# Graph attention layer followed by a top-two routed low-rank expert feed-forward

A Trainium2 kernel in Tile, and a series of changes to it. Each change is traced through the code, then its result is given.

The kernel works on pairs of graphs: pass q of `for q in range(NQ + 2)` runs, for q below NQ, the seven block products of `project(q)` on the tensor engine, and the tasks in eight gaps, placed before each product and after the last, carry the attention, normalisation, routing and feed-forward of earlier pairs. The products accumulate in the two two-bank slots of `ps_w`, which `down_dense` also uses, all other matmuls use the four one-bank slots of `ps_m`, and the vector and scalar engines move the results to SBUF. SBUF is divided into `const`, `work` and `small`, where tiles of one tag share a fixed number of slots. The framework derives the semaphores from the recorded reads and writes, and a slot passes to the next tile of its tag only when every access to the previous one is complete.

## The inputs

The reference program's inputs, by name, type and shape:

~~~text
x: float32 [128, 128, 1024]
adj: int32 [128, 128, 128]
L0_gnn_W: float32 [1, 1024, 1024]
L0_gnn_a: float32 [1, 16, 128, 1]
L0_ffn_router_w: float32 [8, 1024]
L0_ffn_lora_down: float32 [8, 16, 1024]
L0_ffn_lora_up: float32 [8, 1024, 16]
~~~

## The kernel

This version passes the check below.

~~~python
from contextlib import ExitStack
import concourse.bass as bass
import concourse.tile as tile
from concourse import mybir
from concourse.masks import make_identity
from concourse._compat import with_exitstack
F32 = mybir.dt.float32
F32R = mybir.dt.float32r
BF16 = mybir.dt.bfloat16
I32 = mybir.dt.int32
U32 = mybir.dt.uint32
U16 = mybir.dt.uint16
AF = mybir.ActivationFunctionType
ALU = mybir.AluOpType
AX = mybir.AxisListType
NEG_INF = -9000000000000000.0
NO_ENTRY = -3.0e38
ALPHA = 0.2
EPS = 1e-5
TINY = 1e-30
@with_exitstack
def adj_ffn_kernel(
    ctx: ExitStack,
    tc: tile.TileContext,
    x: bass.AP,
    x_t: bass.AP,
    adj: bass.AP,
    adj_t: bass.AP,
    w: bass.AP,
    w_t: bass.AP,
    a_t: bass.AP,
    router_c: bass.AP,
    down_t: bass.AP,
    router_t: bass.AP,
    up_t: bass.AP,
    out: bass.AP,
):
    nc = tc.nc
    B, N, D = x.shape
    P = 128
    KC = D // P
    KH = KC // 2
    F = 64
    H = D // F
    ER = up_t.shape[0]
    E = router_t.shape[1]
    R = ER // E
    TOP = 2
    GR = TOP * R
    HALF = 512
    NH = D // HALF
    HPH = HALF // F
    CPH = HALF // P
    NG, _, G, _ = adj.shape
    RP = P // G
    RD = D // RP
    QC = HALF // 2
    HPQ = QC // F
    QE = QC + HPQ
    assert N == P and ER == P and E == 8 and G == 4 and G * GR == P
    const = ctx.enter_context(tc.tile_pool(name="const", bufs=1))
    work = ctx.enter_context(tc.tile_pool(name="work", bufs=2))
    small = ctx.enter_context(tc.tile_pool(name="small", bufs=3))
    ps_w = ctx.enter_context(tc.tile_pool(name="ps_w", bufs=2, space=bass.MemoryType.PSUM))
    ps_m = ctx.enter_context(tc.tile_pool(name="ps_m", bufs=4, space=bass.MemoryType.PSUM))
    ctx.enter_context(tc.manual_schedule(engines={
        mybir.EngineType.PE, mybir.EngineType.DVE, mybir.EngineType.Activation,
        mybir.EngineType.Pool, mybir.EngineType.SP}))
    X, XT, MV, RSTD, WH, SC, PARTS, PH, SUMS, ATT, TT, ACC = ({} for _ in range(12))
    GRP = {}
    dram = ctx.enter_context(tc.tile_pool(name="dram", bufs=1, space=bass.MemoryType.DRAM))
    table = dram.tile([E * P, KC * R], F32, name="table")
    router_table = dram.tile([P, E * KC], F32, name="router_table")
    B11, B21, B22, T1, T2, T3, NT4 = range(7)
    w_sb = const.tile([P, 7, KH, 2, QE], F32, name="w_sb")
    BLOCK = [[B11, B21], [T1, B22]]
    MAIN, SCORES = slice(0, QC), slice(QC, QE)
    def in_two(t):
        return t.rearrange("p (j c) -> p j c", j=2)
    def load_x(q):
        for i in (2 * q, 2 * q + 1):
            X[i] = work.tile([P, D], F32, tag="x", name="xn", bufs=10)
            nc.sync.dma_start(X[i], x[i])
    def load_xt(q):
        XT[q] = work.tile([P, 2, KC, P], F32, tag="xt", name="xt")
        for t in range(2):
            nc.sync.dma_start(XT[q][:, t], x_t[2 * q + t])
    def load_adj(g):
        adj_i = work.tile([P, G, N], I32, tag="adj_i", name="adj_i", bufs=1)
        nc.sync.dma_start(adj_i, adj[g])
        adj_f = work.tile([P, G, N], F32R, tag="adj_f", name="adj_f")
        nc.gpsimd.dma_start(adj_f, adj_t[g])
        GRP[g] = {"adj_i": adj_i, "adj_f": adj_f}
    def w_at(h, k):
        return w_sb[:, BLOCK[h][k // KH], k % KH]
    a_cols = small.tile([P, 2, KC], F32, tag="a_cols", name="a_cols", bufs=1)
    nc.scalar.dma_start(a_cols, a_t)
    xt = XT[0] = work.tile([P, 2, KC, P], F32, tag="xt", name="xt")
    nc.sync.dma_start(xt[:, 0, 0:KH], x_t[0, :, 0:KH])
    for k in range(0, KH, 2):
        nc.sync.dma_start(w_sb[:, B11, k:k + 2], w[:, 0, k:k + 2])
    nc.sync.dma_start(w_sb[:, B21], w[:, 1])
    nc.sync.dma_start(xt[:, 0, KH:KC], x_t[0, :, KH:KC])
    nc.sync.dma_start(xt[:, 1], x_t[1])
    for i, b in ((2, B22), (3, T1)):
        nc.sync.dma_start(w_sb[:, b], w[:, i])
    for i in range(2):
        X[i] = work.tile([P, D], F32, tag="x", name="xn", bufs=10)
    nc.sync.dma_start(X[0], x[0])
    wt_sb = work.tile([P, KH, D], F32, tag="y_t", name="wt_sb", bufs=1)
    wt_at = [wt_sb[:, c] for c in range(KH)]
    wt_at += [work.tile([P, D], F32, tag="x", name="wt", bufs=10) for _ in range(KH)]
    nc.sync.dma_start(wt_sb, w_t[:, 0:KH])
    for c in range(KH, KC):
        nc.sync.dma_start(wt_at[c], w_t[:, c])
    nc.sync.dma_start(X[1], x[1])
    first_s3 = work.tile([P, 2, KH, P], F32, tag="x", name="first_s3", bufs=10)[:, 0]
    scratch = work.tile([P, D], F32, tag="x", name="scratch", bufs=10)
    router_sb = const.tile([P, E, RD], F32, name="router_sb")
    router_k = small.tile([P, E, KC], F32, tag="router_k", name="router_k", bufs=1)
    down_sb = work.tile([P, G * TOP, R, KC], F32, tag="down", name="down_sb", bufs=1)
    def load_experts():
        nc.sync.dma_start(router_sb, router_t)
        nc.sync.dma_start(router_k, router_c)
        nc.sync.dma_start(down_sb, down_t)
    mean_of, sum_of = (work.tile([P, P], F32, tag="dn", name=n) for n in ("mean_of", "sum_of"))
    nc.vector.memset(mean_of, 1.0 / D)
    nc.vector.memset(sum_of, 1.0 / 32)
    def stay_busy(n, of):
        idle = ps_m.tile([P, P], F32, tag="pm", name="idle")
        for _ in range(n):
            nc.tensor.matmul(idle, of, of, start=True, stop=True)
    stay_busy(9, mean_of)
    ident = const.tile([P, P], F32, name="ident")
    make_identity(nc, ident)
    half_pow = const.tile([P, 1], F32, name="half_pow")
    nc.vector.memset(half_pow, -0.5)
    fold = small.tile([P, H], F32, tag="fold", name="fold", bufs=1)
    nc.vector.tensor_reduce(fold, ident.rearrange("p (t h) -> p h t", t=KH)[:, 0:H], AX.X, ALU.add)
    ones = const.tile([P, P], F32, name="ones")
    nc.vector.memset(ones, 1.0)
    of_graph = const.tile([P, G], F32, name="of_graph")
    nc.vector.tensor_reduce(of_graph, ident.rearrange("p (g r) -> p g r", g=G), AX.X, ALU.add)
    slot = const.tile([P, G * TOP], F32, name="slot")
    nc.vector.tensor_reduce(slot, ident.rearrange("p (j r) -> p j r", r=R), AX.X, ALU.add)
    order = const.tile([P, E], F32, name="order")
    for e in range(E):
        nc.vector.memset(order[:, e:e + 1], float(E - e))
    own_order = const.tile([P, 1], F32, name="own_order")
    at_slot = small.tile([P, G * TOP], F32, tag="own", name="at_slot", bufs=2)
    nc.vector.tensor_tensor(at_slot, slot, order, ALU.mult)
    nc.vector.tensor_reduce(own_order, at_slot, AX.X, ALU.add)
    a_two = work.tile([P, KC, 32], F32, tag="up", name="a_two", bufs=1)
    w_mean, ROWS = [], []
    def place_a():
        nc.vector.memset(a_two, 0.0)
        for half in range(2):
            for f in range(2):
                rows, chunks = slice(f * F, (f + 1) * F), slice(half * KH, (half + 1) * KH)
                nc.vector.tensor_tensor(a_two[rows, chunks, 2 * half + f],
                                        a_cols[rows, 0, chunks], a_cols[rows, 1, chunks], ALU.add)
    def fourths(*parts):
        sizes = [rows[0].free_size() for rows in parts]
        pc = ps_m.tile([P, HALF], F32, tag="pm", name="pc")[:, 0:sum(sizes)]
        at = 0
        for rows, n in zip(parts, sizes):
            for u in range(2):
                for c in range(KH):
                    nc.tensor.matmul(pc[c * 32:(c + 1) * 32, at:at + n], mean_of[:, 0:32],
                                     rows[u * KH + c], start=(u == 0), stop=(u == 1),
                                     tile_position=(0, c * 32))
            at += n
        part = work.tile([P, HALF], F32, tag="hp", name="part")[:, 0:at]
        nc.scalar.copy(part, pc)
        return part
    def partial_means(h):
        return fourths([w_at(h, k)[:, :, MAIN] for k in range(KC)])
    def column_means(part):
        pc = ps_m.tile([P, HALF], F32, tag="pm", name="w_mean")
        nc.tensor.matmul(pc, sum_of, part, start=True, stop=True)
        w_mean.append(in_two(pc))
    def center_block(h, b):
        part = w_sb[:, b, :, :, MAIN]
        nc.vector.tensor_tensor(part, part, w_mean[h][:, None].to_broadcast(part.shape),
                                ALU.subtract)
    def score_rows(n, half):
        if half == 0:
            ROWS.append(ps_m.tile([P, HALF], F32, tag="pm", name="rows"))
        for t in range(KH):
            c = half * KH + t
            nc.tensor.matmul(ROWS[n][t * 32:(t + 1) * 32], a_two[:, c],
                             wt_at[c][:, n * HALF:(n + 1) * HALF],
                             start=(half == 0), stop=(half == 1), tile_position=(0, t * 32))
    def center_rows():
        rows = ROWS
        sums = small.tile([P, NH], F32, tag="sums", name="sums", bufs=1)
        for n in range(NH):
            nc.vector.tensor_reduce(sums[:, n:n + 1], rows[n], AX.X, ALU.add)
        less = small.tile([P, 1], F32, tag="less", name="less", bufs=1)
        nc.vector.tensor_tensor(less, sums[:, 0:1], sums[:, 1:2], ALU.add)
        nc.vector.tensor_scalar(less, less, -1.0 / D, None, op0=ALU.mult)
        turned = work.tile([P, NH, HALF], F32, tag="tt", name="score_rows")
        for n in range(NH):
            nc.scalar.activation(turned[:, n], rows[n], AF.Identity, bias=less)
        return turned
    def turn_rows(turned):
        for u in range(2):
            pt = ps_m.tile([P, KH, P], F32, tag="pm", name="cols")
            for k in range(KH):
                nc.tensor.transpose(pt[:, k], turned[:, u, k * P:(k + 1) * P], ident)
            for half in range(2):
                nc.scalar.copy(
                    a_two[:, u * KH:(u + 1) * KH, half * HPH:(half + 1) * HPH].rearrange(
                        "p k (t f) -> p k t f", f=2),
                    pt.rearrange("p k (t r) -> p k t r", t=KH)[:, :, :, 2 * half:2 * half + 2])
    def score_columns():
        def own(u, h):
            return a_two[:, u * KH:(u + 1) * KH, h * HPH:(h + 1) * HPH].rearrange(
                "p k (j c) -> p k j c", j=2)
        of = {b: w_sb[:, b, :, :, SCORES] for b in range(7)}
        b11, b21, b22, b12 = own(0, 0), own(1, 0), own(1, 1), own(0, 1)
        nc.gpsimd.tensor_copy(of[B11], b11)
        nc.gpsimd.tensor_tensor(of[T3], b22, b12, ALU.subtract)
        nc.gpsimd.tensor_tensor(of[T2], of[T3], b11, ALU.add)
        nc.gpsimd.tensor_copy(of[B21], b21)
        nc.gpsimd.tensor_tensor(of[T1], b22, of[T2], ALU.subtract)
        nc.gpsimd.tensor_copy(of[B22], b22)
        nc.gpsimd.tensor_tensor(of[NT4], b21, of[T2], ALU.subtract)
    def first_scores():
        ps = ps_m.tile([P, HALF], F32, tag="pm", name="ps")[:, 0:2 * P]
        for u in range(2):
            for c in range(KH):
                k = u * KH + c
                nc.tensor.matmul(ps[c * 32:(c + 1) * 32], a_two[:, k], xt[:, :, k],
                                 start=(u == 0), stop=(u == 1), tile_position=(0, c * 32))
        part = work.tile([P, 2, P], F32, tag="hp", name="part")
        nc.scalar.copy(part, ps.rearrange("p (t n) -> p t n", t=2))
        return part
    def turn_scores(part):
        ps = ps_m.tile([P, HALF], F32, tag="pm", name="ps")
        for t in range(2):
            nc.tensor.matmul(ps[:, t * H:(t + 1) * H], part[:, t], fold, start=True, stop=True)
        SC[0] = small.tile([P, 2, H], F32, tag="sc0", name="sc0", bufs=1)
        nc.scalar.copy(SC[0], ps[:, 0:2 * H].rearrange("p (t h) -> p t h", t=2))
    def table_parts():
        return fourths([down_sb.rearrange("p e r k -> p k (e r)")[:, k] for k in range(KC)])
    def router_sums():
        sums = small.tile([P, E], F32, tag="sums", name="sums", bufs=1)
        nc.vector.tensor_reduce(sums, router_sb, AX.X, ALU.add)
        return sums
    down_row = up_row = None
    def experts(part, sums):
        nonlocal down_row, up_row
        pr = ps_m.tile([P, HALF], F32, tag="pm", name="pr")
        nc.tensor.matmul(pr[:, 0:ER], sum_of, part, start=True, stop=True)
        nc.tensor.matmul(pr[:, ER:ER + E], mean_of, sums, start=True, stop=True)
        nc.vector.scalar_tensor_tensor(
            router_sb, pr[:, ER:ER + E, None].to_broadcast([P, E, RD]), -1.0 / G, router_sb,
            op0=ALU.mult, op1=ALU.add)
        nc.vector.scalar_tensor_tensor(
            router_k, pr[:, ER:ER + E, None].to_broadcast([P, E, KC]), -1.0 / G, router_k,
            op0=ALU.mult, op1=ALU.add)
        nc.sync.dma_start(router_table, router_k.rearrange("p e k -> p (e k)"))
        down = down_sb.rearrange("p e r k -> p (e r) k")
        nc.vector.tensor_tensor(down, down, pr[:, 0:ER, None].to_broadcast([P, ER, KC]),
                                ALU.subtract)
        nc.sync.dma_start(table.rearrange("(e p) c -> p e c", p=P),
                          down_sb.rearrange("p e r k -> p e (r k)"))
        rows = work.tile([P, P], I32, tag="hp", name="rows")
        nc.gpsimd.iota(rows, pattern=[[0, G * TOP], [1, R]], base=E * R, channel_multiplier=0)
        at_r = work.tile([P, P], F32, tag="hp", name="at_r")
        nc.vector.tensor_tensor(at_r, rows, ident, ALU.mult)
        up_row = const.tile([P, 1], F32, name="up_row")
        nc.vector.tensor_reduce(up_row, at_r, AX.X, ALU.add)
        row = small.tile([P, 1], I32, tag="row", name="row", bufs=1)
        nc.gpsimd.iota(row, pattern=[[0, 1]], base=E * P, channel_multiplier=1)
        down_row = const.tile([P, 1], F32, name="down_row")
        nc.vector.tensor_copy(down_row, row)
    def stats(i, mv):
        st = small.tile([P, NH, 6], F32, tag="stats", name="stats")
        for h in range(NH):
            nc.vector.bn_stats(st[:, h, :], X[i][:, h * HALF:(h + 1) * HALF])
        nc.vector.bn_aggr(mv[:, i % 2], st)
    def rstd_of(dst, var):
        nc.gpsimd.tensor_scalar(dst, var, EPS, None, op0=ALU.add)
        nc.gpsimd.tensor_tensor(dst, dst, half_pow.to_broadcast([P, 2]), ALU.pow)
    def first_stats(i):
        q = i // 2
        if i % 2 == 0:
            MV[q] = small.tile([P, 2, 2], F32, tag="mv", name="mv")
        stats(i, MV[q])
        if i % 2:
            RSTD[q] = small.tile([P, 2], F32, tag="rstd", name="rstd")
            rstd_of(RSTD[q], MV.pop(q)[:, :, 1])
    def sums_of(i):
        q, t = divmod(i, 2)
        if t == 0:
            MV[q] = small.tile([P, 2, 6], F32, tag="row_sums", name="row_sums", bufs=2)
        mv = MV[q][:, t]
        for h in range(NH):
            nc.scalar.activation(scratch[:, h * HALF:(h + 1) * HALF],
                                 X[i][:, h * HALF:(h + 1) * HALF], AF.Identity,
                                 accum_out=mv[:, h:h + 1])
        nc.gpsimd.tensor_tensor(mv[:, 2:3], mv[:, 0:1], mv[:, 1:2], ALU.add)
        nc.gpsimd.tensor_scalar(mv[:, 3:4], mv[:, 2:3], -1.0 / D, None, op0=ALU.mult)
    def less():
        got = small.tile([P, 3], F32, tag="less", name="less", bufs=1)
        nc.gpsimd.tensor_scalar(got, MV[0][:, 0, 0:3], -1.0, None, op0=ALU.mult)
        return got
    def squares_of(q):
        for t in range(2):
            mv = MV[q][:, t]
            nc.scalar.activation(scratch, X[2 * q + t], AF.Square, bias=mv[:, 3:4],
                                 accum_out=mv[:, 4:5])
        RSTD[q] = small.tile([P, 2], F32, tag="rstd", name="rstd")
        nc.gpsimd.tensor_scalar(RSTD[q], MV.pop(q)[:, :, 4], 1.0 / D, EPS, op0=ALU.mult,
                                op1=ALU.add)
        nc.gpsimd.tensor_tensor(RSTD[q], RSTD[q], half_pow.to_broadcast([P, 2]), ALU.pow)
    def pair_sums(q):
        xt = XT[q]
        a11, a12 = xt[:, 0, 0:KH], xt[:, 0, KH:KC]
        a21, a22 = xt[:, 1, 0:KH], xt[:, 1, KH:KC]
        s1, s2, s4 = (work.tile([P, KH, P], F32, tag=n, name=n, bufs=b)
                      for n, b in (("s1", 1), ("s2", 1), ("s4", 2)))
        nc.gpsimd.tensor_tensor(s1, a21, a22, ALU.add)
        nc.gpsimd.tensor_tensor(s2, s1, a11, ALU.subtract)
        s3 = a21 if q else first_s3
        nc.gpsimd.tensor_tensor(s3, a11, a21, ALU.subtract)
        nc.gpsimd.tensor_tensor(s4, a12, s2, ALU.subtract)
        SUMS[q] = (s1, s2, s3, s4)
    def group_adj(g):
        st = GRP[g]
        nz = work.tile([P, G, N], F32, tag="hp", name="nz")
        nc.vector.tensor_scalar(nz, st["adj_i"], 0.0, None, op0=ALU.not_equal)
        n = small.tile([P, 2, G], F32, tag="n", name="n")
        nc.vector.tensor_reduce(n[:, 0], nz, AX.X, ALU.add)
        nc.gpsimd.tensor_scalar(n[:, 1], n[:, 0], -1.0, float(N), op0=ALU.mult, op1=ALU.add)
        full = small.tile([P, G], F32, tag="full", name="full")
        nc.gpsimd.tensor_scalar(full, n[:, 1], 0.0, NO_ENTRY, op0=ALU.is_equal, op1=ALU.mult)
        neg = small.tile([P, G], F32, tag="negv", name="negv")
        nc.gpsimd.tensor_scalar(neg, full, NEG_INF, None, op0=ALU.min)
        st.update(n=n, neg=neg)
    def project(q):
        xt = XT.pop(q)
        a11, a12, a22 = xt[:, 0, 0:KH], xt[:, 0, KH:KC], xt[:, 1, KH:KC]
        s1, s2, s3, s4 = SUMS.pop(q)
        wh = WH[q] = work.tile([P, 3, 2, QE], F32, tag="wh", name="wh", bufs=1)
        if q:
            SC[q] = small.tile([P, 2, HPQ], F32, tag="sc", name="sc")
        PARTS[q] = work.tile([P, 2, 2 * NH, HALF], F32R, tag="parts", name="parts", bufs=1)
        cols = slice(0, QE) if q else MAIN
        def bank():
            return ps_w.tile([P, 2, HALF], F32, tag="pw", name="pw")
        def product(dst, first, lhs, rhs, half_way=None):
            order = [(j, k) for j in range(2) for k in range(KH)]
            if q == 0:
                order.sort(key=lambda at: at[1])
            for at, (j, k) in enumerate(order):
                if half_way and at == KH:
                    half_way()
                nc.tensor.matmul(dst[:, j, cols], lhs[:, k, :], w_sb[:, rhs, k, j, cols],
                                 start=(first and k == 0), stop=(k == KH - 1),
                                 skip_group_check=not first)
        def read(dst, src, plus):
            nc.vector.tensor_tensor(dst[:, :, cols], src[:, :, cols], plus[:, :, cols], ALU.add)
        p1 = work.tile([P, 2, QE], F32, tag="p1", name="p1", bufs=1)
        WH["p1"] = p1
        banks = {}
        def to(name):
            if name not in banks:
                banks[name] = bank()
                return banks[name], True
            return banks[name], False
        def product_1():
            product(*to("x"), a11, B11)
            nc.scalar.copy(p1[:, :, cols], banks["x"][:, :, cols])
        def product_2():
            product(*to("x"), a12, B21, None if q else keep("", column_means, "part 0")[0])
            WH[q, 0] = banks["x"]
            if q:
                high(q, 0)
                nc.scalar.copy(SC[q], banks["x"][:, :, SCORES])
        def product_6():
            product(*to("y"), s2, T2)
            read(wh[:, 1], banks["y"], p1)
        def product_5():
            product(*to("y"), s1, T1)
            read(wh[:, 2], banks["y"], p1)
            if q == 0:
                read(wh[:, 2], banks["z"], wh[:, 2])
        def product_7():
            product(*to("z"), s3, T3, None if q else keep("", column_means, "part 1")[0])
            if q:
                read(wh[:, 2], banks["z"], wh[:, 2])
        def product_3():
            product(*to("y"), s4, B22)
            read(wh[:, 0], banks["y"], p1)
        def product_4():
            product(*to("z"), a22, NT4, None if q else keep("scores", first_scores)[0])
            read(wh[:, 1], banks["z"], wh[:, 1])
        for step in ((product_1, product_6, product_2, product_5, product_7, product_3, product_4)
                     if q else
                     (product_1, product_2, product_7, product_6, product_5, product_3, product_4)):
            step()
            yield
    def of_block(q, b):
        wh = WH[q][:, b - 1] if b else WH[q, 0]
        return wh[:, :, MAIN], RSTD[q][:, b // 2:b // 2 + 1]
    def high(q, b):
        block, rstd = of_block(q, b)
        nc.scalar.mul(in_two(PARTS[q][:, 0, b]), block, rstd)
    def low(q, b):
        block, rstd = of_block(q, b)
        nc.vector.scalar_tensor_tensor(in_two(PARTS[q][:, 1, b]), block, rstd,
                                       in_two(PARTS[q][:, 0, b].bitcast(F32)),
                                       op0=ALU.mult, op1=ALU.subtract)
    def attention_weights(q):
        g, first = divmod(2 * q, G)
        st = GRP[g]
        shape = [P, 2, H]
        pair = slice(first, first + 2)
        neg = st["neg"][:, pair, None].to_broadcast(shape)
        rstd = RSTD[q]
        e = small.tile(shape, F32, tag="e", name="e", bufs=2)
        blocks = e.rearrange("p t (h j c) -> p (t h) j c", h=NH, j=2)
        sc = SC.pop(q)
        for dst, raw in (((blocks[:, 1:], WH[q][:, :, :, SCORES]), (blocks[:, 0], sc)) if q
                         else ((e, sc),)):
            nc.vector.scalar_tensor_tensor(dst, raw, ALPHA, raw, op0=ALU.mult, op1=ALU.max)
        nc.vector.tensor_mul(e, e, rstd[:, :, None].to_broadcast(shape))
        m = small.tile(shape, F32, tag="m", name="m", bufs=2)
        nc.vector.tensor_tensor(m, e, neg, ALU.max)
        p = small.tile([P, 2, 2, H], F32, tag="p", name="p", bufs=2)
        nc.vector.tensor_tensor(p[:, 0], e, m, ALU.subtract)
        nc.vector.tensor_tensor(p[:, 1], neg, m, ALU.subtract)
        nc.scalar.activation(p, p, AF.Exp)
        low(q, 2)
        z = small.tile([P, 2, 2, H], F32, tag="z", name="z", bufs=2)
        nc.vector.tensor_mul(z, p, st["n"][:, :, pair, None].to_broadcast(z.shape))
        den = small.tile(shape, F32, tag="den", name="den", bufs=2)
        nc.vector.scalar_tensor_tensor(den, z[:, 0], TINY, z[:, 1], op0=ALU.add, op1=ALU.add)
        nc.vector.reciprocal(den, den)
        ATT[q] = small.tile(shape, F32, tag="att", name="att")
        nc.vector.tensor_mul(ATT[q], p[:, 0], den)
    def attend(i):
        g, t = divmod(i, G)
        q = i // 2
        PH[i] = [ps_m.tile([P, HALF], F32, tag="pm", name="ph") for _ in range(NH)]
        for h in range(NH):
            for s in range(2):
                nc.tensor.matmul(PH[i][h], GRP[g]["adj_f"][:, t, :], PARTS[q][:, s, NH * (i % 2) + h],
                                 start=(s == 0), stop=(s == 1))
    def update(i):
        att = ATT[i // 2]
        xt = X[i]
        hp = work.tile([P, D], F32, tag="hp", name="hp")
        for h, ph in enumerate(PH.pop(i)):
            nc.vector.tensor_tensor(
                hp[:, h * HALF:(h + 1) * HALF].rearrange("p (h f) -> p h f", f=F),
                ph.rearrange("p (h f) -> p h f", f=F),
                att[:, i % 2, h * HPH:(h + 1) * HPH, None].to_broadcast([P, HPH, F]),
                ALU.mult,
            )
        ex = work.tile([P, D], F32, tag="ex", name="ex", bufs=1)
        nc.scalar.activation(ex, hp, AF.Exp)
        nc.vector.scalar_tensor_tensor(xt, hp, 0.0, xt, op0=ALU.max, op1=ALU.add)
        q, t = divmod(i, 2)
        if t == 0:
            ACC[q] = small.tile([P, 3, 2], F32, tag="acc", name="acc", bufs=2)
        acc = ACC[q][:, :, t:t + 1]
        nc.vector.scalar_tensor_tensor(xt, ex, 1.0, xt, op0=ALU.min, op1=ALU.add,
                                       accum_out=acc[:, 0])
        nc.vector.tensor_scalar(acc[:, 1], acc[:, 0], -1.0 / D, None, op0=ALU.mult)
    def squares(i):
        acc, t = ACC[i // 2], i % 2
        unread = work.tile([P, D], BF16, tag="unread", name="unread", bufs=1)
        nc.scalar.activation(unread, X[i], AF.Square, bias=acc[:, 1, t:t + 1],
                             accum_out=acc[:, 2, t:t + 1])
    def second_stats(q):
        g, first = divmod(2 * q, G)
        st = GRP[g]
        if first == 0:
            for n in ("rstd", "mul", "off"):
                st[n] = small.tile([P, G], F32, tag=n + "2", name=n + "2")
        rstd, mul, off = (st[n][:, first:first + 2] for n in ("rstd", "mul", "off"))
        acc = ACC.pop(q)
        nc.gpsimd.tensor_scalar(rstd, acc[:, 2], 1.0 / D, EPS, op0=ALU.mult, op1=ALU.add)
        nc.gpsimd.tensor_tensor(rstd, rstd, half_pow.to_broadcast([P, 2]), ALU.pow)
        if first:
            row_devs(g)
        nc.gpsimd.tensor_scalar(mul, rstd, 1.0, None, op0=ALU.add)
        nc.gpsimd.tensor_tensor(off, acc[:, 1], rstd, ALU.mult)
        nc.gpsimd.tensor_scalar(off, off, -1.0, None, op0=ALU.add)
    def y_of(i):
        g, t = divmod(i, G)
        if t == 0:
            GRP[g]["y_t"] = work.tile([P, KC, G * P], F32, tag="y_t", name="y_t", bufs=1)
        return GRP[g]["y_t"][:, :, t * P:(t + 1) * P]
    def turn(i):
        halves = work.tile([P, 2, D], U16, tag="hp", name="halves")
        nc.scalar.copy(halves, X[i].bitcast(U16).rearrange("p (d s) -> p s d", s=2))
        TT[i] = work.tile([P, 2 * KC, P], U16, tag="tt", name="tt")
        nc.sync.dma_start(TT[i], halves.rearrange("p s d -> p (s d)"), transpose=True)
    def rejoin(i):
        nc.scalar.copy(y_of(i).bitcast(U16).rearrange("p k (n s) -> p s k n", s=2),
                       TT.pop(i).rearrange("p (s k) n -> p s k n", s=2))
    def turn_at_end(i):
        TT[i] = [ps_m.tile([P, CPH, P], F32, tag="pm", name="pt") for _ in range(NH)]
        for h, pt in enumerate(TT[i]):
            for c in range(CPH):
                k = h * CPH + c
                nc.tensor.transpose(pt[:, c, :], X[i][:, k * P:(k + 1) * P], ident)
    def keep_turned(i):
        y = y_of(i)
        for h, pt in enumerate(TT.pop(i)):
            (nc.vector.tensor_copy if h and i == B - 1 else nc.scalar.copy)(
                y[:, h * CPH:(h + 1) * CPH], pt)
    def join(i):
        g, t = divmod(i, G)
        nc.scalar.activation(X[i], X[i], AF.Identity, bias=GRP[g]["off"][:, t:t + 1],
                             scale=GRP[g]["mul"][:, t:t + 1])
    def first_row(i):
        g, t = divmod(i, G)
        if t == 0:
            GRP[g]["rows"] = dram.tile([G, D], F32, tag="rows", name="rows", bufs=2)
        nc.sync.dma_start(GRP[g]["rows"][t:t + 1], X[i][0:1])
    def spread_rows(g):
        st = GRP[g]
        st["row"] = small.tile([P, RD], F32, tag="first_row", name="first_row", bufs=2)
        nc.scalar.dma_start(st["row"], st["rows"].rearrange("g (c d) -> (g c) d", d=RD))
    def row_devs(g):
        st = GRP[g]
        if g < NG - 1:
            st["add"] = small.tile([P, G * E + G], F32, tag="add", name="add", bufs=1)
        nc.gpsimd.tensor_scalar(st["add"][:, G * E:], st["rstd"], ident[:, 0:1], None,
                                op0=ALU.mult)
    def row_parts(g):
        st = GRP[g]
        prod = work.tile([P, E, RD], F32, tag="hp", name="prod")
        nc.vector.tensor_tensor(prod, router_sb, st["row"][:, None].to_broadcast([P, E, RD]),
                                ALU.mult)
        part = small.tile([P, E], F32, tag="part", name="part", bufs=1)
        nc.vector.tensor_reduce(part, prod, AX.X, ALU.add)
        nc.vector.tensor_tensor(st["add"][:, 0:G * E].rearrange("p (g e) -> p g e", g=G),
                                of_graph[:, :, None].to_broadcast([P, G, E]),
                                part[:, None].to_broadcast([P, G, E]), ALU.mult)
    def turned_parts(g, last):
        st = GRP[g]
        n = 1 if last else G - 1
        if not last:
            st["add"] = small.tile([P, G * E + G], F32, tag="add", name="add", bufs=1)
        add = st["add"][:, 0:G * E].rearrange("p (g e) -> p g e", g=G)[:, G - 1:G] if last else (
            st["add"][:, 0:(G - 1) * E].rearrange("p (g e) -> p g e", e=E))
        shape = [P, n, E, KC]
        prod = work.tile(shape, F32, tag="hp", name="prod")
        router = router_all.rearrange("p (o e k) -> p o e k", o=1, e=E)
        if last:
            pieces = [(pt.rearrange("p (o c) n -> p o n c", o=1)[:, :, 0:1],
                       slice(h * CPH, (h + 1) * CPH)) for h, pt in enumerate(TT[g * G + G - 1])]
        else:
            pieces = [(st["y_t"].rearrange("p k (g n) -> p g n k", g=G)[:, 0:n, 0:1],
                       slice(0, KC))]
        for rows, k in pieces:
            part = prod[:, :, :, k]
            nc.vector.tensor_tensor(part, rows.to_broadcast(part.shape),
                                    router[:, :, :, k].to_broadcast(part.shape), ALU.mult)
        nc.vector.tensor_reduce(add, prod, AX.X, ALU.add)
    def logits(g):
        st = GRP[g]
        st["pl"] = ps_m.tile([P, HALF], F32, tag="pm", name="pl")
        st["dev"] = st["pl"][:, G * E:G * E + G]
        if g < NG - 1:
            nc.tensor.matmul(st["pl"][:, 0:G * E + G], ones, st["add"], start=True, stop=True)
            return
        nc.tensor.matmul(st["pl"][:, 0:G * E], ones, st["add"][:, 0:G * E], start=True, stop=True)
        down_dense(g, 2, 2, range(0, 5))
        st["dev"] = ps_m.tile([P, HALF], F32, tag="pm", name="dev")[:, 0:G]
        nc.tensor.matmul(st["dev"], ones, st["add"][:, G * E:], start=True, stop=True)
        down_dense(g, 2, 2, range(5, KC))
    def choose(g):
        st = GRP[g]
        shape = [P, G, E]
        lg = small.tile(shape, F32, tag="lg", name="lg", bufs=1)
        nc.vector.tensor_copy(lg, st["pl"][:, 0:G * E].rearrange("p (g e) -> p g e", g=G))
        top = small.tile([P, TOP, G], F32, tag="top", name="top", bufs=2)
        val = small.tile([P, 2, G, TOP], F32, tag="val", name="val", bufs=2)
        mark = small.tile(shape, F32, tag="mark", name="mark", bufs=2)
        by_order = order[:, None].to_broadcast(shape)
        for s in range(TOP):
            if s:
                nc.vector.tensor_tensor(mark, by_order,
                                        val[:, 0, :, 0:1].to_broadcast(shape), ALU.is_equal)
                nc.vector.scalar_tensor_tensor(lg, mark, NO_ENTRY, lg, op0=ALU.mult, op1=ALU.add)
            nc.vector.tensor_reduce(top[:, s], lg, AX.X, ALU.max)
            nc.vector.tensor_tensor(mark, lg, top[:, s, :, None].to_broadcast(shape), ALU.is_equal)
            nc.vector.tensor_tensor(mark, mark, by_order, ALU.mult)
            nc.vector.tensor_reduce(val[:, 0, :, s], mark, AX.X, ALU.max)
        pr = small.tile([P, 2, G], F32, tag="pr", name="pr", bufs=2)
        nc.vector.tensor_tensor(pr[:, 0], top[:, 1], top[:, 0], ALU.subtract)
        nc.vector.tensor_tensor(pr[:, 0], pr[:, 0], st["dev"], ALU.mult)
        st.update(val=val, pr=pr)
    def own(val, name):
        mine = small.tile([P, G * TOP], F32, tag="own", name="own", bufs=2)
        nc.vector.tensor_tensor(mine, val.rearrange("p g s -> p (g s)"), slot, ALU.mult)
        got = small.tile([P, 1], F32, tag=name, name=name)
        nc.vector.tensor_reduce(got, mine, AX.X, ALU.add)
        return got
    def ratio(g):
        pr = GRP[g]["pr"]
        nc.scalar.activation(pr[:, 1], pr[:, 0], AF.Exp)
    def weigh(g):
        st = GRP[g]
        gate, pr = st["val"][:, 1], st["pr"]
        nc.vector.tensor_scalar(gate[:, :, 0], pr[:, 1], 1.0, None, op0=ALU.add)
        nc.vector.reciprocal(gate[:, :, 0], gate[:, :, 0])
        nc.vector.tensor_mul(gate[:, :, 1], pr[:, 1], gate[:, :, 0])
        if g < NG - 1:
            st["gate"] = own(gate, "gate")
    def fetch(g):
        st = GRP[g]
        chosen = st["val"][:, 0]
        at_down = small.tile([P, G * TOP], U32, tag="at_down", name="at_down", bufs=2)
        nc.vector.tensor_scalar(at_down, chosen.rearrange("p g s -> p (g s)"), float(-P), down_row,
                                op0=ALU.mult, op1=ALU.add)
        at_up = small.tile([P, 1], U32, tag="at_up", name="at_up", bufs=2)
        nc.vector.tensor_scalar(at_up, own(chosen, "of_slot"), float(-R), up_row, op0=ALU.mult,
                                op1=ALU.add)
        st["down"] = work.tile([P, G * TOP * R, KC], F32, tag="down", name="down", bufs=1)
        for j in range(G * TOP):
            nc.gpsimd.indirect_dma_start(
                out=st["down"][:, j * R:(j + 1) * R].rearrange("p r k -> p (r k)"), out_offset=None, in_=table,
                in_offset=bass.IndirectOffsetOnAxis(ap=at_down[:, j:j + 1], axis=0))
        st["up"] = work.tile([P, D], F32, tag="up", name="up", bufs=1)
        nc.gpsimd.indirect_dma_start(
            out=st["up"], out_offset=None, in_=up_t,
            in_offset=bass.IndirectOffsetOnAxis(ap=at_up[:, 0:1], axis=0))
    def ffn_down(g):
        st = GRP[g]
        pd = ps_m.tile([P, HALF], F32, tag="pm", name="pd")
        for k in range(KC):
            for t in range(G):
                nc.tensor.matmul(pd[t * GR:(t + 1) * GR, 0:P],
                                 st["down"][:, t * GR:(t + 1) * GR, k],
                                 st["y_t"][:, k, t * P:(t + 1) * P],
                                 start=(k == 0), stop=(k == KC - 1),
                                 tile_position=(0, t * GR))
        st["dn"] = work.tile([P, P], F32, tag="dn", name="dn")
        nc.scalar.mul(st["dn"], pd[:, 0:P], st["gate"])
    def ffn_up(part):
        g, h = part
        st = GRP[g]
        cols = slice(h * HALF, (h + 1) * HALF)
        pu = [ps_m.tile([P, HALF], F32, tag="pm", name="pu") for _ in range(G)]
        for t in range(G):
            rows = slice(t * GR, (t + 1) * GR)
            nc.tensor.matmul(pu[t], st["dn"][rows], st["up"][rows, cols], start=True, stop=True,
                             tile_position=(t * GR, 0))
        for t in range(G):
            y = X[g * G + t]
            nc.vector.scalar_tensor_tensor(y[:, cols], pu[t], st["rstd"][:, t:t + 1], y[:, cols],
                                           op0=ALU.mult, op1=ALU.add)
            if h:
                nc.sync.dma_start(out[g * G + t], X.pop(g * G + t))
    block = [w_sb[:, b].rearrange("p k j c -> p (k j c)") for b in (B11, B21)]
    up_all = block[0][:, 0:D]
    down_of_rows = block[0][:, D:2 * D].rearrange("p (e r k) -> p e r k", e=E, r=R)
    down_all = block[1][:, 0:D].rearrange("p (k e r) -> p k e r", e=E, r=R)
    router_all = block[1][:, D:D + E * KC]
    def load_all():
        nc.sync.dma_start(down_of_rows.rearrange("p e r k -> p e (r k)"),
                          table.rearrange("(e p) c -> p e c", p=P))
        nc.sync.dma_start(up_all, up_t)
    def load_router():
        nc.sync.dma_start(router_all, router_table)
    def order_all():
        nc.scalar.copy(down_all, down_of_rows.rearrange("p e r k -> p k e r"))
    def down_dense(g, t, n, chunks=range(8)):
        st = GRP[g]
        if "pd" not in st:
            st["pd"] = ps_w.tile([P, 2, HALF], F32, tag="pw", name="pd_all")[:, 0]
        cols = slice(t * P, (t + n) * P)
        for k in chunks:
            nc.tensor.matmul(st["pd"][:, cols], down_all[:, k].rearrange("p e r -> p (e r)"),
                             st["y_t"][:, k, cols], start=(k == 0), stop=(k == KC - 1))
    def gates_dense(g):
        st = GRP[g]
        val = st["val"].rearrange("p v g s -> p v (g s)")
        hit = small.tile([P, G * TOP], F32, tag="own", name="hit", bufs=2)
        nc.vector.tensor_scalar(hit, val[:, 0], own_order, None, op0=ALU.is_equal)
        nc.vector.tensor_tensor(hit, hit, val[:, 1], ALU.mult)
        gate = small.tile([P, G], F32, tag="gate_all", name="gate_all", bufs=1)
        nc.vector.tensor_reduce(gate, hit.rearrange("p (g s) -> p g s", g=G), AX.X, ALU.add)
        st["dn"] = work.tile([P, G, P], F32, tag="s1", name="dn_all", bufs=1)
        pd = st["pd"].rearrange("p (t n) -> p t n", t=G)
        for t in (slice(0, 1), slice(1, G)):
            nc.vector.tensor_tensor(st["dn"][:, t], pd[:, t],
                                    gate[:, t, None].to_broadcast(pd[:, t].shape), ALU.mult)
    def up_dense(g):
        st = GRP[g]
        for t in range(G):
            y = X.pop(g * G + t)
            for h in range(NH):
                cols = slice(h * HALF, (h + 1) * HALF)
                pu = ps_m.tile([P, HALF], F32, tag="pm", name="pu")
                nc.tensor.matmul(pu, st["dn"][:, t], up_all[:, cols], start=True, stop=True)
                nc.vector.scalar_tensor_tensor(y[:, cols], pu, st["rstd"][:, t:t + 1], y[:, cols],
                                               op0=ALU.mult, op1=ALU.add)
                (nc.sync, nc.scalar)[h].dma_start(out[g * G + t, :, cols], y[:, cols])
    def combine(dst, x, y, op):
        nc.vector.tensor_tensor(w_sb[:, dst, :, :, MAIN], w_sb[:, x, :, :, MAIN],
                                w_sb[:, y, :, :, MAIN], op)
    def keep_c11():
        bank = WH[0, 0]
        WH[0, 0] = work.tile([P, 2, QC], F32, tag="hp", name="c11")
        nc.scalar.copy(WH[0, 0], bank[:, :, MAIN])
    def correct(less, halves):
        c, by = (WH[0, 0], less[:, 2:3]) if halves == 2 else (WH["p1"][:, :, MAIN], less[:, 0:1])
        nc.vector.scalar_tensor_tensor(c, w_mean[0], by, c, op0=ALU.mult, op1=ALU.add)
    got = {}
    def keep(name, f, *of):
        def task():
            got[name] = f(*(got.get(o, o) for o in of))
        return (task,)
    def prepare(gaps):
        gaps[0] += [(place_a,), (pair_sums, 0)]
        gaps[1] += [keep("part 0", partial_means, 0)]
        gaps[2] += [(keep_c11,), keep("part 1", partial_means, 1),
                    (center_block, 0, B11), (combine, T3, B22, T1, ALU.subtract),
                    (combine, T2, T3, B11, ALU.add)]
        gaps[3] += [(center_block, 1, B22), (combine, T1, B22, T2, ALU.subtract),
                    (sums_of, 0), keep("less", less), keep("", correct, "less", 1),
                    (load_adj, 0)]
        gaps[4] += [(score_rows, 0, 0), keep("", correct, "less", 2),
                    (center_block, 0, B21), (combine, NT4, B21, T2, ALU.subtract),
                    (sums_of, 1), (squares_of, 0), (high, 0, 0)]
        gaps[5] += [(score_rows, 0, 1), (score_rows, 1, 0), (score_rows, 1, 1), (load_experts,),
                    keep("turned", center_rows)]
        gaps[6] += [keep("", turn_rows, "turned"), (score_columns,), (low, 0, 0)]
        gaps[7] += [keep("", turn_scores, "scores")]
    NQ = B // 2
    for q in range(NQ + 2):
        gaps = [[] for _ in range(8)]
        if q == 0:
            prepare(gaps)
        g, part = divmod(q - 2, 2)
        ffn = 0 <= g < NG
        if ffn and not part:
            gaps[6] += [(logits, g), (choose, g)]
            if g < NG - 1:
                gaps[6].append((fetch, g))
        if q < NQ:
            gaps[6] += [(high, q, 3), (high, q, 1)]
            gaps[7].append((high, q, 2))
        if ffn and not part:
            gaps[6].append((ratio, g))
            if g == NG - 1:
                gaps[6].append((weigh, g))
        if 0 < q <= NQ:
            i = 2 * q - 2
            gaps[0].append((attention_weights, q - 1))
            gaps[1] += [(attend, i), (update, i)]
            gaps[2].append((attend, i + 1))
            if q < NQ:
                gaps[2] += [(turn, i), (update, i + 1), (squares, i)]
                gaps[3] += [(turn, i + 1), (squares, i + 1), (second_stats, q - 1)]
                gaps[4].append((rejoin, i))
                gaps[5].append((rejoin, i + 1))
            else:
                gaps[2] += [(squares, i), (update, i + 1), (turn_at_end, i),
                            (keep_turned, i)]
                gaps[3] += [(squares, i + 1), (turned_parts, NG - 1, False),
                            (turn_at_end, i + 1), (stay_busy, 1, ident), (turned_parts, NG - 1, True),
                            (keep_turned, i + 1), (second_stats, q - 1)]
            gaps[5 if q < NQ else 7] += [(join, i), (join, i + 1)]
            if i < B - G:
                gaps[1].append((first_row, i))
                gaps[2].append((first_row, i + 1))
        if q + 1 < NQ:
            if q:
                gaps[3].append((first_stats, 2 * q + 2))
            gaps[4 if q else 5].append((pair_sums, q + 1))
            if q:
                gaps[4].append((first_stats, 2 * q + 3))
        if ffn and not part:
            if g < NG - 1:
                gaps[3].append((spread_rows, g))
                gaps[4].append((row_parts, g))
        if q == NQ - 1:
            gaps[1].append((load_all,))
            gaps[3].append((load_router,))
            gaps[5].append((order_all,))
        if q == NQ:
            gaps[2].insert(1, (down_dense, NG - 1, 0, 2, range(0, 4)))
            gaps[3][0:0] = [(down_dense, NG - 1, 0, 2, range(4, 8)), (stay_busy, 2, ident)]
        if ffn and part and g == NG - 1:
            gaps[0] += [(gates_dense, g), (up_dense, g)]
        elif ffn and part:
            gaps[0].append((weigh, g))
            gaps[4].insert(0, (ffn_down, g))
            gaps[5].insert(0, (ffn_up, (g, 0)))
            gaps[6].append((ffn_up, (g, 1)))
        if q % 2 == 0 and q < NQ:
            gaps[5].append((group_adj, q // 2))
            if q // 2 + 1 < NG:
                gaps[5].append((load_adj, q // 2 + 1))
        if q < NQ:
            if q:
                gaps[3].insert(0, (low, q, 0))
            gaps[6 if q else 7] += [(low, q, 3), (low, q, 1)]
        if q + 1 < NQ:
            load_xt(q + 1)
            load_x(q + 1)
        if q == 0:
            gaps[7] += [(sums_of, 2), (sums_of, 3)]
        if q == 1:
            gaps[0].append((squares_of, 1))
            gaps[5] += [keep("tables", table_parts), keep("router", router_sums)]
            gaps[7].append(keep("", experts, "tables", "router"))
        products = project(q) if q < NQ else iter(())
        for gap in gaps:
            for f, *args in gap:
                f(*args)
            next(products, None)
def kernel(x, adj, L0_gnn_W, L0_gnn_a, L0_ffn_router_w, L0_ffn_lora_down, L0_ffn_lora_up):
    import numpy as np
    import concourse.bacc as bacc
    from concourse.bass_utils import run_bass_kernel_spmd
    x, adj = np.asarray(x), np.asarray(adj)
    W, a = np.asarray(L0_gnn_W), np.asarray(L0_gnn_a)
    router = np.asarray(L0_ffn_router_w)
    down, up = np.asarray(L0_ffn_lora_down), np.asarray(L0_ffn_lora_up)
    E, R, D = down.shape
    B, N, _ = x.shape
    P, G = 128, 4
    W = W.reshape(D, D)
    a = a.reshape(a.shape[1], 2, -1).transpose(1, 0, 2).reshape(2, D)
    blocks = W.reshape(2, D // P // 2, P, 2, 2, D // 4)
    w_l = np.zeros((P, 4, D // P // 2, 2, D // 4 + 4), W.dtype)
    for b, (u, h) in enumerate(((0, 0), (1, 0), (1, 1), (0, 1))):
        w_l[:, b, :, :, :D // 4] = blocks[u, :, :, h].transpose(1, 0, 2, 3)
    laid = {
        "x": x,
        "x_t": x.reshape(B, N, D // P, P).transpose(0, 3, 2, 1),
        "adj": adj.reshape(B // G, G, N, N).transpose(0, 2, 1, 3),
        "adj_t": adj.reshape(B // G, G, N, N).transpose(0, 3, 1, 2),
        "w": w_l,
        "w_t": W.T.reshape(D // P, P, D).transpose(1, 0, 2),
        "a_t": a.reshape(2, D // P, P).transpose(2, 0, 1),
        "router_c": router.reshape(E, D // P, P).transpose(2, 0, 1),
        "down_t": down.reshape(E, R, D // P, P).transpose(3, 0, 1, 2),
        "router_t": np.tile(router.reshape(E, P // G, -1).transpose(1, 0, 2), (G, 1, 1)),
        "up_t": up.transpose(0, 2, 1).reshape(E * R, D),
    }
    nc = bacc.Bacc("TRN2", target_bir_lowering=False, num_devices=1)
    arrays, args = {}, []
    for name, v in laid.items():
        v = np.ascontiguousarray(v)
        arrays[f"in_{name}"] = v
        args.append(nc.dram_tensor(f"in_{name}", v.shape, mybir.dt.from_np(v.dtype),
                                   kind="ExternalInput").ap())
    args.append(nc.dram_tensor("out_y", x.shape, F32, kind="ExternalOutput").ap())
    with tile.TileContext(nc) as tc:
        adj_ffn_kernel(tc, *args)
    r = run_bass_kernel_spmd(nc, [arrays], core_ids=[0])
    return r.results[0]["out_y"]
~~~

## The check

Each version is built for the chip and then run in the instruction-level simulator with its race detector on. The run must end, and the outputs must be finite and agree with the reference within bounds. A version can fail by a data race (a PSUM bank conflict among them), a semaphore race, a deadlock, NaN or inf, wrong values, a read of memory that it has not written, or a refusal by the build. The simulator fills memory that was never written with NaN and refuses most reads of bytes that still belong to an earlier tile. Tile gives a tile its slot at its first write; tiles of one tag take their slots in the order in which the code first writes them, while other ready work may be reordered; a deadlock over slots is found when the kernel is built.

## Change 1, to the kernel above

~~~diff
--- before.py
+++ after.py
@@ -6,7 +6,6 @@
 from concourse._compat import with_exitstack
 F32 = mybir.dt.float32
 F32R = mybir.dt.float32r
-BF16 = mybir.dt.bfloat16
 I32 = mybir.dt.int32
 U32 = mybir.dt.uint32
 U16 = mybir.dt.uint16
@@ -361,9 +360,11 @@
                 nc.tensor.matmul(dst[:, j, cols], lhs[:, k, :], w_sb[:, rhs, k, j, cols],
                                  start=(first and k == 0), stop=(k == KH - 1),
                                  skip_group_check=not first)
+        def temp(tag):
+            return work.tile([P, 2, QE], F32, tag=tag, name=tag, bufs=1)
         def read(dst, src, plus):
             nc.vector.tensor_tensor(dst[:, :, cols], src[:, :, cols], plus[:, :, cols], ALU.add)
-        p1 = work.tile([P, 2, QE], F32, tag="p1", name="p1", bufs=1)
+        p1, u2, u4 = (temp(n) for n in ("p1", "u2", "u4"))
         WH["p1"] = p1
         banks = {}
         def to(name):
@@ -382,12 +383,12 @@
                 nc.scalar.copy(SC[q], banks["x"][:, :, SCORES])
         def product_6():
             product(*to("y"), s2, T2)
-            read(wh[:, 1], banks["y"], p1)
+            read(u2, banks["y"], p1)
         def product_5():
             product(*to("y"), s1, T1)
-            read(wh[:, 2], banks["y"], p1)
+            read(u4, banks["y"], p1)
             if q == 0:
-                read(wh[:, 2], banks["z"], wh[:, 2])
+                read(wh[:, 2], banks["z"], u4)
         def product_7():
             product(*to("z"), s3, T3, None if q else keep("", column_means, "part 1")[0])
             if q:
@@ -397,7 +398,7 @@
             read(wh[:, 0], banks["y"], p1)
         def product_4():
             product(*to("z"), a22, NT4, None if q else keep("scores", first_scores)[0])
-            read(wh[:, 1], banks["z"], wh[:, 1])
+            read(wh[:, 1], banks["z"], u2)
         for step in ((product_1, product_6, product_2, product_5, product_7, product_3, product_4)
                      if q else
                      (product_1, product_2, product_7, product_6, product_5, product_3, product_4)):
@@ -464,33 +465,40 @@
         ex = work.tile([P, D], F32, tag="ex", name="ex", bufs=1)
         nc.scalar.activation(ex, hp, AF.Exp)
         nc.vector.scalar_tensor_tensor(xt, hp, 0.0, xt, op0=ALU.max, op1=ALU.add)
-        q, t = divmod(i, 2)
+        if i < B - 2:
+            nc.vector.scalar_tensor_tensor(xt, ex, 1.0, xt, op0=ALU.min, op1=ALU.add)
+        else:
+            acc = ACC[i] = small.tile([P, 4], F32, tag="row_sums", name="acc", bufs=2)
+            nc.vector.scalar_tensor_tensor(xt, ex, 1.0, xt, op0=ALU.min, op1=ALU.add,
+                                           accum_out=acc[:, 0:1])
+            nc.gpsimd.tensor_scalar(acc[:, 1:2], acc[:, 0:1], -1.0 / D, None, op0=ALU.mult)
+    def second_stats(i):
+        g, t = divmod(i, G)
+        st = GRP[g]
         if t == 0:
-            ACC[q] = small.tile([P, 3, 2], F32, tag="acc", name="acc", bufs=2)
-        acc = ACC[q][:, :, t:t + 1]
-        nc.vector.scalar_tensor_tensor(xt, ex, 1.0, xt, op0=ALU.min, op1=ALU.add,
-                                       accum_out=acc[:, 0])
-        nc.vector.tensor_scalar(acc[:, 1], acc[:, 0], -1.0 / D, None, op0=ALU.mult)
-    def squares(i):
-        acc, t = ACC[i // 2], i % 2
-        unread = work.tile([P, D], BF16, tag="unread", name="unread", bufs=1)
-        nc.scalar.activation(unread, X[i], AF.Square, bias=acc[:, 1, t:t + 1],
-                             accum_out=acc[:, 2, t:t + 1])
-    def second_stats(q):
-        g, first = divmod(2 * q, G)
-        st = GRP[g]
-        if first == 0:
             for n in ("rstd", "mul", "off"):
                 st[n] = small.tile([P, G], F32, tag=n + "2", name=n + "2")
-        rstd, mul, off = (st[n][:, first:first + 2] for n in ("rstd", "mul", "off"))
-        acc = ACC.pop(q)
-        nc.gpsimd.tensor_scalar(rstd, acc[:, 2], 1.0 / D, EPS, op0=ALU.mult, op1=ALU.add)
-        nc.gpsimd.tensor_tensor(rstd, rstd, half_pow.to_broadcast([P, 2]), ALU.pow)
-        if first:
-            row_devs(g)
-        nc.gpsimd.tensor_scalar(mul, rstd, 1.0, None, op0=ALU.add)
-        nc.gpsimd.tensor_tensor(off, acc[:, 1], rstd, ALU.mult)
-        nc.gpsimd.tensor_scalar(off, off, -1.0, None, op0=ALU.add)
+        if t % 2 == 0:
+            st["mv"] = small.tile([P, 2, 2], F32, tag="mv", name="mv")
+        mv = st["mv"]
+        if i < B - 2:
+            stats(i, mv)
+        else:
+            acc = ACC[i]
+            nc.gpsimd.tensor_scalar(mv[:, t % 2, 0:1], acc[:, 1:2], -1.0, None, op0=ALU.mult)
+            nc.gpsimd.tensor_scalar(mv[:, t % 2, 1:2], acc[:, 2:3], 1.0 / D, None, op0=ALU.mult)
+        if t % 2:
+            rstd, mul, off = (st[n][:, t - 1:t + 1] for n in ("rstd", "mul", "off"))
+            rstd_of(rstd, mv[:, :, 1])
+            if t == G - 1:
+                row_devs(g)
+            nc.gpsimd.tensor_scalar(mul, rstd, 1.0, None, op0=ALU.add)
+            nc.gpsimd.tensor_tensor(off, mv[:, :, 0], rstd, ALU.mult)
+            nc.gpsimd.tensor_scalar(off, off, -1.0, -1.0, op0=ALU.mult, op1=ALU.add)
+    def squares_at_end(i):
+        acc = ACC[i]
+        junk = work.tile([P, D], F32, tag="tt", name="junk")
+        nc.scalar.activation(junk, X[i], AF.Square, bias=acc[:, 1:2], accum_out=acc[:, 2:3])
     def y_of(i):
         g, t = divmod(i, G)
         if t == 0:
@@ -761,16 +769,19 @@
             gaps[1] += [(attend, i), (update, i)]
             gaps[2].append((attend, i + 1))
             if q < NQ:
-                gaps[2] += [(turn, i), (update, i + 1), (squares, i)]
-                gaps[3] += [(turn, i + 1), (squares, i + 1), (second_stats, q - 1)]
+                gaps[2].append((second_stats, i))
+            if q < NQ:
+                gaps[3].append((second_stats, i + 1))
+                gaps[2] += [(turn, i), (update, i + 1)]
+                gaps[3].insert(0, (turn, i + 1))
                 gaps[4].append((rejoin, i))
                 gaps[5].append((rejoin, i + 1))
             else:
-                gaps[2] += [(squares, i), (update, i + 1), (turn_at_end, i),
+                gaps[2] += [(squares_at_end, i), (update, i + 1), (turn_at_end, i),
                             (keep_turned, i)]
-                gaps[3] += [(squares, i + 1), (turned_parts, NG - 1, False),
+                gaps[3] += [(squares_at_end, i + 1), (turned_parts, NG - 1, False),
                             (turn_at_end, i + 1), (stay_busy, 1, ident), (turned_parts, NG - 1, True),
-                            (keep_turned, i + 1), (second_stats, q - 1)]
+                            (keep_turned, i + 1), (second_stats, i), (second_stats, i + 1)]
             gaps[5 if q < NQ else 7] += [(join, i), (join, i + 1)]
             if i < B - G:
                 gaps[1].append((first_row, i))
~~~

The change adds temporaries u2 and u4 for the partial sums of product_6 and product_5, and computes the second statistics with stats on all graphs except the last two, which use squares_at_end. Two things are to be checked: whether the addend that product_7 reads for q above zero is the sum product_5 formed, and whether each "mv" tile keeps its slot until second_stats has read it.

`product_5` issues `read(u4, banks["y"], p1)`, so its sum lies in `u4`. For q = 0 the next line adds `banks["z"]` to `u4` and stores into `wh[:, 2]`. For q above zero that line is skipped, and the next step, `product_7`, issues `read(wh[:, 2], banks["z"], wh[:, 2])`.

At q = 1, `wh` is a new tile of a tag with `bufs=1`. The steps before `product_7` write `p1`, `u2`, `PARTS[1]`, `SC[1]` and `u4`, and nothing in `wh`. The vector add is therefore the tile's first write and at the same time a read of plane 2, which only pair 0's `wh` has filled, in its `MAIN` columns. Those bytes still belong to the earlier tile. In those columns a chip would add pair 0's values in place of `u4`.

Tag "mv" has three slots. `second_stats` opens a tile in gap 2 and reads it in gap 3 (in pass NQ, both in gap 3); `first_stats` opens its own after that and finishes in gap 4. Two are live at most, so this place holds. The version breaks at the add of `product_7` for q = 1.

Verdict: it reads memory that it has not written, or goes out of bounds.

Result: the version read memory that it had not written, or went out of bounds.

~~~text
RuntimeError: Attempt to read data for sbuf tensor wh_428 (id: 77) accessed memory that's potentially conflicting with
  - wh_169 (line 346, id: 39)
~~~

## Change 2, to the kernel above

~~~diff
--- before.py
+++ after.py
@@ -644,7 +644,7 @@
                                  st["y_t"][:, k, t * P:(t + 1) * P],
                                  start=(k == 0), stop=(k == KC - 1),
                                  tile_position=(0, t * GR))
-        st["dn"] = work.tile([P, P], F32, tag="dn", name="dn")
+        st["dn"] = work.tile([P, P], F32, tag="dnx", name="dn")
         nc.scalar.mul(st["dn"], pd[:, 0:P], st["gate"])
     def ffn_up(part):
         g, h = part
~~~

The change gives the tile that ffn_down stores in st["dn"] the tag "dnx" in place of "dn", which mean_of and sum_of also carry. Two things are to be checked: whether the work pool with the added "dnx" slots still fits in SBUF, and whether each "dnx" tile stays in its slot until both halves of ffn_up have read it.

`ffn_down` takes its tile from `work`, whose default is two slots, so "dnx" adds two [P, P] F32 slots of 512 bytes per partition, 1,024 in all. With KC = 8 and each slot padded to a multiple of 32 bytes, the tags already there sum to 60,512 bytes in `const` (58,240 for `w_sb`), 144,512 in `work` and 5,536 in `small`, or 210,560. The new total is 211,584. The Trainium skill's "SBUF — State Buffer" leaves about 208 KiB, 212,992 bytes, after the descriptor scratch, so the pools fit.

`ffn_down(g)` stands in gap 4 of pass q = 2g + 3. The two `ffn_up` tasks stand in gaps 5 and 6 of the same pass, and their eight matmuls are the only readers of that tile. The next "dnx" tile is written two passes later and has the second slot.

The third tile reuses the first slot, and its `nc.scalar.mul` waits until those matmuls have finished. They need `st["up"]` and `pu`, nothing from a later pass, so the wait ends. The last group uses `gates_dense` and tag "s1".

Verdict: it passes the check.

Result: the version passed the check.

## Change 3, on top of change 2

~~~diff
--- before.py
+++ after.py
@@ -123,7 +123,8 @@
         nc.sync.dma_start(router_sb, router_t)
         nc.sync.dma_start(router_k, router_c)
         nc.sync.dma_start(down_sb, down_t)
-    mean_of, sum_of = (work.tile([P, P], F32, tag="dn", name=n) for n in ("mean_of", "sum_of"))
+    means = work.tile([P, 2, P], F32, tag="dn", name="means", bufs=1)
+    mean_of, sum_of = means[:, 0], means[:, 1]
     nc.vector.memset(mean_of, 1.0 / D)
     nc.vector.memset(sum_of, 1.0 / 32)
     def stay_busy(n, of):
~~~

The change replaces the two "dn" tiles mean_of and sum_of by the two halves of one tile, means, allocated with bufs=1. Two things are to be checked: whether every matmul that takes mean_of or sum_of gets the same [P, P] values from its slice of means, and whether no other tile needs the single "dn" slot while means is in use.

`means` is [P, 2, P] in F32, so `means[:, 0]` is columns 0 to 127 of each partition and `means[:, 1]` is columns 128 to 255, each with unit step. The two memsets fill the halves separately, with `1.0 / D` and `1.0 / 32`. `stay_busy` and `experts` take the whole first half, `fourths` takes `mean_of[:, 0:32]`, its first 32 columns, and `column_means` and `experts` take the second half. Every operand keeps its shape and holds a single constant, and each matmul waits for the memset of the half it reads. This place holds.

In the version it starts from, tag "dn" belongs to these constants alone: `ffn_down` allocates under "dnx" and `gates_dense` under "s1". The `means` line runs once, so the tag has one tile and one slot count. That slot is 1,024 bytes, as large as the two 512-byte slots replaced. The last reads are in `experts`, in gap 7 of q = 1, and no later tile asks for the slot, so nothing can overwrite it or wait for it.

Verdict: it passes the check.

Result: the version passed the check.

## Change 4, to the kernel above

~~~diff
--- before.py
+++ after.py
@@ -6,7 +6,6 @@
 from concourse._compat import with_exitstack
 F32 = mybir.dt.float32
 F32R = mybir.dt.float32r
-BF16 = mybir.dt.bfloat16
 I32 = mybir.dt.int32
 U32 = mybir.dt.uint32
 U16 = mybir.dt.uint16
@@ -133,6 +132,8 @@
     stay_busy(9, mean_of)
     ident = const.tile([P, P], F32, name="ident")
     make_identity(nc, ident)
+    unread = const.tile([P, 1], F32, name="unread")
+    unread = const.tile([P, 1], F32, name="unread")
     half_pow = const.tile([P, 1], F32, name="half_pow")
     nc.vector.memset(half_pow, -0.5)
     fold = small.tile([P, H], F32, tag="fold", name="fold", bufs=1)
@@ -470,11 +471,10 @@
         acc = ACC[q][:, :, t:t + 1]
         nc.vector.scalar_tensor_tensor(xt, ex, 1.0, xt, op0=ALU.min, op1=ALU.add,
                                        accum_out=acc[:, 0])
-        nc.vector.tensor_scalar(acc[:, 1], acc[:, 0], -1.0 / D, None, op0=ALU.mult)
+        nc.gpsimd.tensor_scalar(acc[:, 1], acc[:, 0], -1.0 / D, None, op0=ALU.mult)
     def squares(i):
         acc, t = ACC[i // 2], i % 2
-        unread = work.tile([P, D], BF16, tag="unread", name="unread", bufs=1)
-        nc.scalar.activation(unread, X[i], AF.Square, bias=acc[:, 1, t:t + 1],
+        nc.scalar.activation(unread.to_broadcast([P, D]), X[i], AF.Square, bias=acc[:, 1, t:t + 1],
                              accum_out=acc[:, 2, t:t + 1])
     def second_stats(q):
         g, first = divmod(2 * q, G)
~~~

The change points the Square output in squares at a broadcast of a one-column const tile, unread, allocated on two identical lines, and moves the scaling of acc to gpsimd. Two things are to be checked: whether the second unread tile obtains the const slot when the first is never written, and whether the activation may write unread.to_broadcast([P, D]) while accum_out still sums all D elements.

Both new lines ask `const`, with `bufs=1`, for a [P, 1] tile of the same name, so they share one tag and one slot. The second line rebinds `unread`, and the first tile has no writer. A slot is given at the first write, so the first tile never takes it, and the tile that `squares` uses would get it. This place holds.

`unread` has one element per partition, and `unread.to_broadcast([P, D])` gives it a free dimension of step 0 and count 1,024. Elsewhere, as with `half_pow.to_broadcast([P, 2])`, such a pattern is an input and only rereads a value. Here it is the activation's output: one instruction writes the same element 1,024 times. No wait can go between two writes of one instruction, so which value stays is undefined, and an output must name each element once.

The sum itself would not suffer: the Trainium skill's "ScalarE activation tables: per-element evaluation and per-set limits" says the accumulator adds the fp32 results, and no line reads `unread`. A chip's statistics would be unharmed, but the build stops at the first call, `squares(0)` in gap 2 of q = 1.

Verdict: the build refuses it.

Result: the version was refused by the build.

~~~text
AssertionError: Activation output 0 (unread_127): the access pattern [[1, 128], [0, 1024]] ([step, count] pairs, steps in elements) names some elements more than once. No semaphore wait can go between two writes of one instruction, and bass does not define which of them stays (an accumulating DMA loses additions). Name each element once, or split the instruction into several, each waiting for the one before to complete.
  line 863, in kernel: adj_ffn_kernel(tc, *args)
  line 822, in adj_ffn_kernel: f(*args)
  line 477, in squares: nc.scalar.activation(unread.to_broadcast([P, D]), X[i], AF.Square, bias=acc[:, 1, t:t + 1],
~~~

## Change 5, on top of change 2

~~~diff
--- before.py
+++ after.py
@@ -6,7 +6,7 @@
 from concourse._compat import with_exitstack
 F32 = mybir.dt.float32
 F32R = mybir.dt.float32r
-BF16 = mybir.dt.bfloat16
+F8 = mybir.dt.float8e4
 I32 = mybir.dt.int32
 U32 = mybir.dt.uint32
 U16 = mybir.dt.uint16
@@ -470,12 +470,12 @@
         acc = ACC[q][:, :, t:t + 1]
         nc.vector.scalar_tensor_tensor(xt, ex, 1.0, xt, op0=ALU.min, op1=ALU.add,
                                        accum_out=acc[:, 0])
-        nc.vector.tensor_scalar(acc[:, 1], acc[:, 0], -1.0 / D, None, op0=ALU.mult)
+        nc.gpsimd.tensor_scalar(acc[:, 1], acc[:, 0], -1.0 / D, None, op0=ALU.mult)
     def squares(i):
         acc, t = ACC[i // 2], i % 2
-        unread = work.tile([P, D], BF16, tag="unread", name="unread", bufs=1)
+        unread = scratch if i < 2 else work.tile([P, D], F8, tag="dn", name="unread", bufs=1)
         nc.scalar.activation(unread, X[i], AF.Square, bias=acc[:, 1, t:t + 1],
-                             accum_out=acc[:, 2, t:t + 1])
+                             accum_out=acc[:, 2, t:t + 1], **({} if i < 2 else {"saturate": False}))
     def second_stats(q):
         g, first = divmod(2 * q, G)
         st = GRP[g]
~~~

The change writes the Square output in squares to scratch for the first two graphs and afterwards to an F8 tile of tag "dn" with bufs=1, and scales acc on gpsimd. Two things are to be checked: whether scratch keeps its "x" slot through squares(1) without blocking later loads, and whether tag "dn" has a slot for each of mean_of, sum_of and unread while it is live.

Tag "x" has `bufs=10`. Its first ten tiles, in order of first write, are `X[0]`, four `wt`, `X[1]`, `X[2]`, `X[3]`, `first_s3` and `scratch`. `X[4]` to `X[7]`, loaded in passes 1 and 2, need four slots, and the four of `wt`, which `score_rows` reads last in gap 5 of q = 0, can serve them. `squares(1)` writes `scratch` in gap 3 of q = 1, and no load needs its slot before `load_x(4)` in pass 3. This place holds.

`mean_of` and `sum_of` are allocated with `tag="dn"` and no `bufs`, so the tag has the two slots that `work` gives by default. `squares(0)` and `squares(1)` use `scratch` and allocate nothing. `squares(2)`, in gap 2 of q = 2, is the first to reach `work.tile([P, D], F8, tag="dn", name="unread", bufs=1)`.

Tiles of one tag share one set of slots, and that set cannot number both 2 and 1. The constants were read last in `experts`, gap 7 of q = 1, so two slots would endanger no data on a chip. The contradiction lies in the allocation, and the build ends at that line.

Verdict: the build refuses it.

Result: the version was refused by the build.

~~~text
AssertionError: In a pool, same tags must have the same bufs, align_bytes and offset, but bufs 1 != 2 or align_bytes 32 != 32 or offset None != None for dn
  line 863, in kernel: adj_ffn_kernel(tc, *args)
  line 822, in adj_ffn_kernel: f(*args)
  line 476, in squares: unread = scratch if i < 2 else work.tile([P, D], F8, tag="dn", name="unread", bufs=1)
~~~

## Change 6, on top of change 3

~~~diff
--- before.py
+++ after.py
@@ -6,7 +6,7 @@
 from concourse._compat import with_exitstack
 F32 = mybir.dt.float32
 F32R = mybir.dt.float32r
-BF16 = mybir.dt.bfloat16
+F8 = mybir.dt.float8e4
 I32 = mybir.dt.int32
 U32 = mybir.dt.uint32
 U16 = mybir.dt.uint16
@@ -471,12 +471,12 @@
         acc = ACC[q][:, :, t:t + 1]
         nc.vector.scalar_tensor_tensor(xt, ex, 1.0, xt, op0=ALU.min, op1=ALU.add,
                                        accum_out=acc[:, 0])
-        nc.vector.tensor_scalar(acc[:, 1], acc[:, 0], -1.0 / D, None, op0=ALU.mult)
+        nc.gpsimd.tensor_scalar(acc[:, 1], acc[:, 0], -1.0 / D, None, op0=ALU.mult)
     def squares(i):
         acc, t = ACC[i // 2], i % 2
-        unread = work.tile([P, D], BF16, tag="unread", name="unread", bufs=1)
+        unread = scratch if i < 2 else work.tile([P, D], F8, tag="dn", name="unread", bufs=1)
         nc.scalar.activation(unread, X[i], AF.Square, bias=acc[:, 1, t:t + 1],
-                             accum_out=acc[:, 2, t:t + 1])
+                             accum_out=acc[:, 2, t:t + 1], **({} if i < 2 else {"saturate": False}))
     def second_stats(q):
         g, first = divmod(2 * q, G)
         st = GRP[g]
~~~

The change sends the Square output in squares to scratch for the first two graphs and then to an F8 tile sharing the single "dn" slot with means, and scales acc on gpsimd. Two things are to be checked: whether every read of mean_of and sum_of precedes the first write of unread, and whether accum_out is independent of the F8 output written with saturate off.

`mean_of` is read by `stay_busy(9, mean_of)`, by `partial_means` in gaps 1 and 2 of q = 0, by `table_parts` in gap 5 of q = 1 and by `experts` in gap 7 of q = 1. `sum_of` is read by `column_means` inside pair 0's products and by `experts`. Later `stay_busy` calls take `ident`.

`squares(0)` and `squares(1)` write `scratch`, whose "x" slot no load needs before `load_x(4)` in pass 3. The first F8 tile belongs to `squares(2)`, in gap 2 of q = 2. Its request agrees with that of `means`: `bufs=1` and 1,024 bytes per partition. Its write waits for the matmuls of `experts`, which need `part` and `sums` from earlier gaps and a `ps_m` slot, nothing from a later pass, so the wait ends. For the slot, each later F8 tile waits only for the ScalarE write before it.

The Trainium skill's "ScalarE activation tables: per-element evaluation and per-set limits" has the accumulator add the fp32 results, so the conversion to F8 touches only the bytes of `unread`. Whatever an overflow leaves there, no line reads it. `acc[:, 1]`, now from gpsimd, is a tracked input of the Square, and `second_stats` reads `acc`, not `unread`.

Verdict: it passes the check.

Result: the version passed the check.
